# A change to a kernel

A Trainium2 kernel in raw Bass. Each change is traced through the code before it is run; then its result is given, and at the end why.

## The inputs

From the reference program:

~~~python
kernel_name = 'mk_dlrm_tower_d1_rec_r8_5e5980'
~~~

The reference program's inputs, by name, type and shape:

~~~text
r_dense_features: float32 [2048, 128]
ids: int32 [2048, 26]
tbl_0: float32 [1000, 128]
tbl_1: float32 [1250, 128]
tbl_2: float32 [12500, 128]
tbl_3: float32 [125000, 128]
tbl_4: float32 [1000, 128]
tbl_5: float32 [1000, 128]
tbl_6: float32 [12500, 128]
tbl_7: float32 [1250, 128]
tbl_8: float32 [1000, 128]
tbl_9: float32 [12500, 128]
tbl_10: float32 [12500, 128]
tbl_11: float32 [12500, 128]
tbl_12: float32 [1250, 128]
tbl_13: float32 [1000, 128]
tbl_14: float32 [12500, 128]
tbl_15: float32 [1250, 128]
tbl_16: float32 [12500, 128]
tbl_17: float32 [1000, 128]
tbl_18: float32 [12500, 128]
tbl_19: float32 [1250, 128]
tbl_20: float32 [1250, 128]
tbl_21: float32 [1250, 128]
tbl_22: float32 [1250, 128]
tbl_23: float32 [1000, 128]
tbl_24: float32 [1250, 128]
tbl_25: float32 [1000, 128]
W_top1: float32 [607, 512]
b_top1: float32 [512]
W_top2: float32 [512, 256]
b_top2: float32 [256]
W_top3: float32 [256, 1]
~~~

## The kernel

This version passes the check below. Parts that the changes do not touch are left out, as marked.

~~~python
from contextlib import ExitStack
import concourse.bass as bass
from concourse import mybir
P = 128
ALU = mybir.AluOpType
ACT = mybir.ActivationFunctionType
F32 = mybir.dt.float32
I32 = mybir.dt.int32
U32 = mybir.dt.uint32
# ... lines 10 to 16 stand in the diff
    F = len(tables)
    N = F + 1
    H1, H2 = w1.shape[1], w2.shape[1]
    M1, M2 = H1 // P, H2 // P
    PAIRS = N * (N - 1) // 2
    R = 2 * P
    ROUNDS = B // R
    assert D == P and B % (2 * R) == 0 and w1.shape[0] == 2 * D + PAIRS and N == VECTORS
    PASSES = ROUNDS // 2
# ... lines 26 to 36 left out
    NP = 32
    PAIR = 2 * N
    SLOT = 64
    assert QS * SLOT == 2 * 512 and PAIR <= SLOT
    NR = N - len(SPREAD)
    groups = [list(range(a, min(a + 4, NR))) for a in range(0, NR, 4)]
    NG = len(groups)
    X = len(SPREAD)
    V = tables[SPREAD[0] - 1].shape[0]
    KP = 125
    KH = 4
    KT = [tables[f - 1].shape[0] // KP for f in SPREAD]
    T0 = [sum(KT[:n]) for n in range(X + 1)]
    LONG, SHORT = max(KT), min(KT)
# ... lines 51 to 57 stand in the diff
    H = H0[X]
    RING = 4
    NB = 3
    LOADS = X // NB
    assert X == 9 and NG == 5 and H % RING == 0 and X % NB == 0 and LOADS % 2 == 1
    with ExitStack() as ctx:
        def sb(name, shape, dt=F32):
            return ctx.enter_context(nc.sbuf_tensor(name, shape, dt))
        def ps(name, shape):
            return ctx.enter_context(nc.psum_tensor(name, shape, F32))
        def sem(name):
            return ctx.enter_context(nc.semaphore(name))
        ident = sb("ident", [P, P])
        idx_sb = sb("idx_sb", [P, 4, NR - 1], I32)
        idx = [idx_sb[:, v] for v in range(4)]
        rows = [sb(f"rows{u}", [P, NR, D]) for u in range(2)]
        vecs = [sb(f"vecs{s}", [P, 2, P, NP]) for s in range(2)]
        inter = sb("inter", [P, JG, P])
        x_hi = sb("x_hi", [P, JG + 1, R], F32R)
        x_lo = sb("x_lo", [P, JG + 1, R], F32R)
# ... lines 78 to 82 left out
        h1_sb = sb("h1_sb", [P, M1, R])
        h2_sb = h1_sb[:, 0:M2, :]
        w_dense1, w_dense2 = [w2_sb[:, m * (M1 // 2):(m + 1) * (M1 // 2), :].rearrange("p m n -> p (m n)") for m in range(2)]
        assert (M1 // 2) * H2 == H1
        ids_sb = [sb(f"ids_sb{n}", [P, NB, R], I32) for n in range(2)]
        ids_first = w2_sb[:, 0:NB, :].bitcast(I32)
        assert H2 == R and LOADS == 3
        y_wide = sb("y_wide", [P, 2 * R])
        y_sb = y_wide[0:1].rearrange("p (r n) -> p r n", r=2)
        unread = y_wide[64:P, 0:448]
        row_of_i = [inter[:, n, 0:kt].bitcast(I32) for n, kt in enumerate((LONG, SHORT))]
# ... lines 94 to 100 stand in the diff
        onehot = [sb(f"onehot{n}", [P, KH, R], F32R) for n in range(RING)]
        W_PIECES = ((0, 2), (4, 5), (2, 4))
        FIRST_W, DENSE_W, LAST_W = range(X, X + 3)
        PIECES = [*range(X), FIRST_W, DENSE_W, LAST_W]
        N_PIECES = X + len(W_PIECES)
        SIZE = SHORT * D
        assert 8 * SIZE <= 2 * P * NP and SIZE == 2 * H1 == M1 * R and sorted(PIECES) == list(range(N_PIECES))
        def split_count(n):
            return PIECES.index(n) + 1 if n < N_PIECES else n + 1
# ... lines 110 to 124 stand in the diff
            if n == DENSE_W:
                return w_dense1
            return h1_sb[:].rearrange("p m r -> p (m r)")
        late_ps = ps("late_ps", [P, 2, 512])
        row_ps = late_ps[:, 0]
        row_of = {LONG: row_ps[:, 0:LONG], SHORT: row_ps[:, LONG:LONG + SHORT]}
# ... lines 131 to 133 left out
        mlp_ps = [ps(f"mlp_ps{m}", [P, 512])[:, 0:R] for m in range(2)]
        flat_dots_ps = dots_ps[:].rearrange("p s c -> p (s c)")
        end_ps = [turn_ps[1][:, 0:R], turn_ps[2][:, 0:R], flat_dots_ps[:, 0:R], flat_dots_ps[:, 512:512 + R]]
        assert M1 == len(end_ps)
        first_h2_sb, end_h2_sb = [rows[0][:, a:a + M2 * R // D, :].rearrange("p s d -> p (s d)").rearrange("p (m r) -> p m r", r=R)
                                  for a in (M2 * R // D, 0)]
        ident_set = sem("ident_set")
        ident_made = sem("ident_made")
        rows_counted = sem("rows_counted")
        rows_cast = sem("rows_cast")
        ids_in = [sem(f"ids_in{n}") for n in range(2)]
        ids_first_in = sem("ids_first_in")
# ... lines 146 to 152 stand in the diff
        lo_made = sem("lo_made")
        pads_zero = sem("pads_zero")
        dense_w_in = sem("dense_w_in")
        mlp_w_in = sem("mlp_w_in")
# ... lines 157 to 161 left out
        gathered = [[sem(f"gathered{u}_{k}") for k in range(NG)] for u in range(2)]
        tiles_begun = sem("tiles_begun")
        pauses_begun = sem("pauses_begun")
        pauses_made = sem("pauses_made")
# ... lines 166 to 169 left out
        onehot_used = sem("onehot_used")
        fetched = sem("fetched")
# ... lines 172 to 184 left out
        def groups_of(tiles):
            return (tiles + 2) * NG
        def static(i):
            return isinstance(i, int)
        def items_made(i, r, k=0):
            return i * (2 * X) + (r + 1) * X + k
        def halves_made(i, r, k=0):
            return i * (2 * H) + (r + 1) * H + H0[k]
        def part_buffer(k, h):
            return onehot[(H0[k] + h) % RING]
        def ids_place(r, k):
            return (r + 1 + k // NB) % 2
# ... lines 197 to 202 stand in the diff
            if k in FIRST_TURNS:
                turns.append(("rows", 0, FIRST_TURNS.index(k)))
        for n in range(ROUNDS - 1):
# ... lines 206 to 221 stand in the diff
            kind, a, k = turns[n]
            if kind == "item":
                return fetched, a * X + k + 1
            kk = a * NG + k
            return (vecs_by_dve if kk % 2 else vecs_by_act), kk // 2 + 1
        def written_out(step, last_step):
            step((0, 0), None)
            for i in range(PASSES - 1):
                step((i, 1), (i, 0))
                step((i + 1, 0), (i, 1))
            last_step(PASSES - 1)
        block = ctx.enter_context(nc.Block())
        @block.sync
        def _(sp):
            def load_idx(i, v):
                sp.dma_start(idx[v][:], ids[bass.ds(i * (4 * P) + v * P, P), :]).then_inc(idx_in[v], 16)
            def load_dense(i, v):
                u = v % 2
                sp.dma_start(rows[u][:, 0, :], dense[bass.ds(i * (4 * P) + v * P, P), :]).then_inc(dense_in[u], 16)
            def load_table(n):
                src = tables[SPREAD[n] - 1].rearrange("(p t) d -> p (t d)", t=KT[n])
                for a, b in ((0, 112), (112, KP)):
                    sp.dma_start(staged_piece(n)[a:b], src[a:b]).then_inc(staged[n], 16)
            def load_ids(i, r, n, place=None):
                r, n = r + n // LOADS, n % LOADS
                if not (static(i) and i == 0 and r == -1):
                    done = (r * LOADS + n + LOADS - 2) // LOADS - 1
                    last = (n - 2) % LOADS * NB + NB
                    sp.wait_ge(compared, halves_made(i, done) + H0[last])
                if place is None:
                    place, filled = ids_sb[ids_place(r, n * NB)], ids_in[ids_place(r, n * NB)]
                else:
                    filled = ids_first_in
                src = ids_by_round[bass.ds(i * 2 + r + 1, 1), n * NB * R:(n + 1) * NB * R]
                sp.dma_start(place[:].rearrange("p k n -> p (k n)"), src.to_broadcast([P, NB * R])).then_inc(filled, 16)
# ... lines 257 to 268 left out
            for n in range(8, X):
                sp.wait_ge(lo_made, split_count((n - 8) * 2 + 1))
                load_table(n)
            sp.dma_start(staged_piece(FIRST_W), w1_laid[:, 0:2 * H1]).then_inc(staged[FIRST_W], 16)
# ... lines 273 to 276 left out
            sp.wait_ge(compared, H)
            sp.dma_start(staged_piece(DENSE_W), w1_laid[:, 4 * H1:5 * H1]).then_inc(staged[DENSE_W], 16)
            sp.dma_start(w_dense2, w1[D + PAIRS:2 * D + PAIRS, :]).then_inc(dense_w_in, 16)
            sp.dma_start(small[:], small_laid[:, :]).then_inc(mlp_w_in, 16)
            load_ids(0, -1, 4)
            def load_last_w1():
                sp.wait_ge(lo_made, split_count(FIRST_W))
                sp.dma_start(staged_piece(LAST_W), w1_laid[:, 2 * H1:4 * H1]).then_inc(staged[LAST_W], 16)
# ... lines 285 to 298 stand in the diff
                load_idx(i + 1, v)
            def write_y(i, r):
                sp.wait_ge(y_kept, i * 2 + r + 1)
                sp.dma_start(out[bass.ds((i * 2 + r) * R, R), :].rearrange("t o -> o t"), y_sb[:, r, :]).then_inc(
                    out_written[r], 16)
            def step(now, prev):
                i, r = now
                last = now == (PASSES - 1, 0)
# ... lines 307 to 314 stand in the diff
                    load_last_w1()
                refill(i, r * 2 + 1)
                if not prev:
                    load_w2()
                if not last:
# ... lines 320 to 325 left out
            for r in range(2):
                sp.sem_inc(out_written[r], 16)
            written_out(step, last_step)
            for r in range(2):
                sp.wait_ge(out_written[r], 16 + 16 * PASSES)
            for v in range(2):
                sp.wait_ge(idx_in[v], 16 * (PASSES + 1))
        @block.gpsimd
        def _(pool):
            PAUSES = NR - 1
            def pause(i, v, n):
# ... lines 337 to 343 stand in the diff
                pool.wait_ge(idx_in[v], i * 16 + 16)
                pool.wait_ge(transposed, i * (4 * NG) + groups_of(v - 1))
                pool.sem_inc(tiles_begun, 1)
                for k, group in enumerate(groups):
                    for s in group:
                        if ORDER[s] and not (static(i) and s not in gathered_of(i * 4 + v, k)):
                            f = ORDER[s]
                            nc.gpsimd.indirect_dma_start(
# ... lines 352 to 358 stand in the diff
            pool.memset(ident[:], 1.0).then_inc(ident_set, 1)
            pool.wait_ge(ident_set, 1)
            pool.affine_select(out=ident[:], in_=ident[:], compare_op=ALU.is_equal, fill=0.0, base=0,
                               pattern=[[-1, P]], channel_multiplier=1).then_inc(ident_made, 1)
            for v in range(4):
                gather_tile(0, v)
            with pool.Fori(0, PASSES - 2) as i:
                for v in range(4):
                    gather_tile(i + 1, v)
            for v in range(4):
                gather_tile(PASSES - 1, v)
        @block.tensor
        def _(pe):
            def transpose_rows(i, v, ks):
                u = v % 2
                for k in ks:
                    n_gathers = len([s for s in groups[k] if ORDER[s]])
                    group = gathered_of(i * 4 + v, k)
                    pe.wait_ge(gathered[u][k], i * (32 * n_gathers) + (v // 2 + 1) * 16 * n_gathers
                               - 16 * (len(groups[k]) - len(group)))
                    if k == 0:
                        pe.wait_ge(dense_in[u], i * 32 + (v // 2 + 1) * 16)
                    if turn_of["rows", i * 4 + v, k] >= 3:
                        pe.wait_ge(*taken(turn_of["rows", i * 4 + v, k] - 3))
                    bank = bank_of("rows", i * 4 + v, k)
                    for n, s in enumerate(group):
                        last = pe.transpose(bank[:, n * P:(n + 1) * P], rows[u][:, s, :], ident[:])
                    last.then_inc(transposed, 1)
            def dots(i, v, u, place=dots_ps):
                vs = vecs[v // 2][:, v % 2]
                first = static(i) and i == 0 and v == 0
                if u == 0:
                    end = (i * 4 + v + 1) * NG
# ... lines 392 to 410 stand in the diff
                before = halves_made(i, r, k)
                turn = turn_of["item", i * 2 + r + 1, k]
                bank = turn_ps[turn % 3][:, 0:R]
                for h, (a, n) in enumerate(PARTS[k]):
                    pe.wait_ge(compared, before + h + 1)
                    if h == 0 and turn >= 3:
                        pe.wait_ge(*taken(turn - 3))
                    for t in range(a, a + n):
                        for part in (t_hi, t_lo):
                            last = pe.matmul(bank, part[0:KP, T0[k] + t, :], part_buffer(k, h)[0:KP, t - a, :],
# ... lines 421 to 438 stand in the diff
            def layer1(i, r, *ms):
                parts = i * 8 + (r + 1) * 4
                for m in ms:
                    if m == 0:
                        pe.wait_ge(lo_made, N_PIECES)
                        pe.wait_ge(x_hi_made, parts)
                        if not (static(i) and i == 0 and r == 0):
# ... lines 446 to 448 left out
                    for at in range(3 * (JG + 1)):
# ... lines 450 to 455 left out
                        last = pe.matmul(mlp_ps[m % 2], w[:, jj, m * P:(m + 1) * P], x[:, jj, :],
                                         start=(at == 0), stop=(at == 3 * (JG + 1) - 1))
                    last.then_inc(h1_done, 1)
            def layer2(i, r, m):
                if m == 0:
                    pe.wait_ge(mlp_w_in, 32)
                    pe.wait_ge(relu1_done, i * (2 * M1) + (r + 1) * M1)
                for k in range(M1):
                    last = pe.matmul(mlp_ps[m], w2_sb[:, k, m * P:(m + 1) * P], h1_sb[:, k, :],
                                     start=(k == 0), stop=(k == M1 - 1))
                last.then_inc(h2_done, 1)
            def layer3(i, r, h2_sb=h2_sb):
                pe.wait_ge(relu2_done, i * (2 * M2) + (r + 1) * M2)
                for k in range(M2):
                    last = pe.matmul(mlp_ps[0][0:1], w3_sb[:, k:k + 1], h2_sb[:, k, :],
                                     start=(k == 0), stop=(k == M2 - 1))
                last.then_inc(y_done, 1)
            def end_of_layers(i):
                parts, before = i * 8 + 8, i * (2 * M1) + M1
                pe.wait_ge(x_hi_made, parts - 1)
                pe.wait_ge(x_lo_made, parts - 1)
                pe.wait_ge(inter_by_act, i * (4 * NA) + 3 * NA + PER_UNIT)
                pe.wait_ge(inter_by_dve, i * (4 * ND) + 3 * ND + PER_UNIT)
# ... lines 479 to 488 stand in the diff
                        else:
                            jj, w, x = at - 2 * JG, w_hi, x_lo
                        if m == 0 and at == 0:
# ... lines 492 to 494 left out
                        last = pe.matmul(end_ps[m], w[:, jj, m * P:(m + 1) * P], x[:, jj, :],
                                         start=False, stop=(at == 3 * JG - 1))
                    last.then_inc(h1_done, 1)
                pe.wait_ge(y_kept, i * 2 + 1)
                for ks in (range(M1 - 1), (M1 - 1,)):
                    for m in range(M2):
                        for k in ks:
                            pe.wait_ge(relu1_done, before + k + 1)
                            last = pe.matmul(mlp_ps[m], w2_sb[:, k, m * P:(m + 1) * P], h1_sb[:, k, :],
                                             start=(k == 0), stop=(k == M1 - 1))
                        if M1 - 1 in ks:
                            last.then_inc(h2_done, 1)
                for k in range(M2):
                    pe.wait_ge(relu2_done, i * (2 * M2) + M2 + k + 1)
                    last = pe.matmul(end_ps[0][0:1], w3_sb[:, k:k + 1], end_h2_sb[:, k, :],
                                     start=(k == 0), stop=(k == M2 - 1))
                last.then_inc(y_done, 1)
            def stay_busy(bank, n):
                for _ in range(n):
                    pe.transpose(bank[:, 0:P], ident[:], ident[:])
            pe.sem_inc(transposed, groups_of(0))
            def step(now, prev):
                i, r = now
                v = r * 2
                if prev:
                    transpose_rows(i, v, (0, 1))
                    fetch(i, r, 0)
                    transpose_rows(i, v, (2, 3, 4))
                    layer1(*prev, 0)
                else:
                    for k in range(X):
                        pe.wait_ge(lo_made, split_count(k))
                        fetch(0, -1, k)
                        if k == 1:
                            pe.wait_ge(ident_made, 1)
                        if k in FIRST_TURNS:
                            transpose_rows(i, v, (FIRST_TURNS.index(k),))
                dots(i, v, 0)
                if not prev:
                    fetch(i, r, 0)
                fetch(i, r, 1)
# ... lines 536 to 538 left out
                    transpose_rows(i, v + 1, (0, 1))
                fetch(i, r, 2)
                dots(i, v, 1)
                if prev:
# ... lines 543 to 552 stand in the diff
                dots(i, v + 1, 1)
                fetch(i, r, 6)
                if prev:
                    layer2(*prev, 1)
                fetch(i, r, 7)
                if prev:
                    layer3(*prev)
# ... lines 560 to 567 stand in the diff
                transpose_rows(i, 3, (0, 1))
                layer1(i, 0, 3)
                transpose_rows(i, 3, (2,))
                layer2(i, 0, 0)
                stay_busy(row_ps, 6)
                transpose_rows(i, 3, (3,))
                stay_busy(row_ps, 4)
# ... lines 575 to 580 stand in the diff
            a, n = groups[k][0], len(gathered_of(i * 4 + v, k))
            eng.wait_ge(transposed, groups_of(i * 4 + v) + k + 1)
            copy(vecs[v // 2][:, v % 2, :, a:a + n],
                 bank_of("rows", i * 4 + v, k)[:, 0:n * P].rearrange("p (f b) -> p b f", f=n)).then_inc(done, 1)
        def products_of(q, a, n, place=dots_ps):
            o = q % 2 * N
            return place[q * 32:q * 32 + N, :, o + a:o + a + n].rearrange("p s j -> p j s")
        def inter_of(u, q, g, a, n):
            return inter[g * 32:g * 32 + N, a:a + n, u * (Q * QS) + q * QS:u * (Q * QS) + (q + 1) * QS]
# ... lines 590 to 592 left out
        def _(act):
            def copy_fetched(i, r, *ks):
                for k in ks:
                    act.wait_ge(onehot_used, halves_made(i, r, k) + len(PARTS[k]))
# ... lines 597 to 604 stand in the diff
                    act.wait_ge(dense_w_sum, 1)
                nc.scalar.copy(piece(n, True), staged_piece(n)).then_inc(hi_made, 1)
            def show(n):
                act.wait_ge(hi_made, split_count(n))
                if n:
                    act.wait_ge(lo_made, split_count(n - 1))
                nc.scalar.copy(shown(n), piece(n, True).bitcast(F32)).then_inc(hi_shown, 1)
            def take_vectors(i, v, *ks):
                for k in ks:
                    assert ((i * 4 + v) * NG + k) % 2 == 0
                    copy_vecs(act, nc.scalar.copy, i, v, k, vecs_by_act)
            def zero_pads(s):
                nc.scalar.copy(vecs[s][:, :, :, N:], inter[:, 0:2, :].rearrange("p t (b o) -> p t b o", o=1).to_broadcast(
                    [P, 2, P, NP - N])).then_inc(pads_zero, 1)
            def take_products(i, v, u, place=dots_ps):
                if u == 0 and not (static(i) and i == 0 and v == 0):
                    act.wait_ge(x_lo_made, i * 8 + v * 2)
                for q in range(Q):
                    act.wait_ge(dots_done, i * (8 * UNITS) + v * 2 * UNITS + u * 2 + q // 2 + 1)
                    for g in range(Q):
                        nc.scalar.copy(inter_of(u, q, g, 0, count[g]),
                                       products_of(q, g * JG, count[g], place)).then_inc(inter_by_act, 1)
            def split_dense(i, v):
                mine = slice((v % 2) * P, (v % 2 + 1) * P)
                nc.scalar.copy(x_hi[:, JG, mine].rearrange("p (h two s) -> p h two s", two=2, s=QS),
                               in_turn(vecs[v // 2][:, v % 2, :, 0])).then_inc(x_hi_made, 1)
            def split_input(i, v, dense_too=True):
# ... lines 632 to 636 left out
                nc.scalar.copy(x_hi[:, 0:JG, mine], inter[:]).then_inc(x_hi_made, 1)
            def rectify1(i, r, *ms):
                for m in ms:
                    if m == 0:
                        act.wait_ge(mlp_w_in, 32)
# ... lines 642 to 651 stand in the diff
                    nc.scalar.activation(h2_sb[:, m, :], mlp_ps[m], ACT.Relu,
                                         bias=b2_sb[:, m:m + 1]).then_inc(relu2_done, 1)
            def step(now, prev):
                i, r = now
                v = r * 2
                if prev:
                    take_vectors(i, v, 0)
                    copy_fetched(i, r, 0)
                    take_vectors(i, v, 2, 4)
                    rectify1(*prev, 0)
                else:
                    split(0)
                    show(0)
                    split(1)
                    show(1)
                    split(2)
                    act.wait_ge(pads_zero, 1)
                    zero_pads(0)
                    for n in range(X):
                        copy_fetched(0, -1, n)
                        if n + 3 < X:
                            split(n + 3)
                        if n + 2 < SHORTS:
                            show(n + 2)
                        if n in FIRST_TURNS[::2]:
                            take_vectors(i, v, FIRST_TURNS.index(n))
                    act.wait_ge(lo_made, split_count(X - 1))
# ... lines 679 to 681 left out
                if not prev:
                    copy_fetched(i, r, 0)
                copy_fetched(i, r, 1)
                if prev:
                    rectify1(*prev, 1)
                else:
                    split(FIRST_W)
                    take_vectors(i, v + 1, 1)
                copy_fetched(i, r, 2)
                take_products(i, v, 1)
                if prev:
                    take_vectors(i, v + 1, 1)
                    rectify1(*prev, 2, 3)
                else:
                    split(DENSE_W)
# ... lines 697 to 706 stand in the diff
                    rectify2(*prev, 0, 1)
                else:
                    split(LAST_W)
                split_input(i, v + 1)
# ... lines 711 to 718 stand in the diff
                take_vectors(i, 3, 1)
                rectify1(i, 0, 3)
                split_input(i, 2)
                act.wait_ge(*taken(turn_of["rows", i * 4 + 3, 0]))
                split_dense(i, 3)
# ... lines 724 to 731 stand in the diff
                for m in range(M2):
                    act.wait_ge(h2_done, i * (2 * M2) + M2 + m + 1)
                    nc.scalar.activation(end_h2_sb[:, m, :], mlp_ps[m], ACT.Relu,
                                         bias=b2_sb[:, m:m + 1]).then_inc(relu2_done, 1)
            written_out(step, last_step)
        @block.vector
        def _(dve):
            def compare(i, r, k, first=0, last=None):
                r, k = r + k // X, k % X
                before = halves_made(i, r, k)
                for h, (a, n) in list(enumerate(PARTS[k]))[first:last]:
                    home = ids_sb[ids_place(r, k)][0:KP, k % NB, :]
                    if r < 0 and k >= (LOADS - 1) * NB:
                        home = ids_first[0:KP, k % NB, :]
                        if h == 0:
                            dve.wait_ge(ids_first_in, 16)
                    elif h == 0:
                        dve.wait_ge(ids_in[ids_place(r, k)], ids_count(i, r, k))
                    if not (static(before) and before + h < RING):
                        dve.wait_ge(onehot_used, before + h - RING + 1)
                    dve.tensor_tensor(
                        part_buffer(k, h)[0:KP, 0:n],
# ... lines 754 to 767 stand in the diff
            for n, kt in enumerate((LONG, SHORT)):
                dve.tensor_copy(row_of[kt], row_of_i[n]).then_inc(rows_cast, 1)
            dve.wait_ge(rows_cast, 2)
            def split(n):
                if n < SHORTS:
                    dve.wait_ge(hi_shown, n + 1)
                else:
                    dve.wait_ge(hi_made, split_count(n))
                dve.tensor_tensor(piece(n, False), staged_piece(n),
                                  shown(n) if n < SHORTS else piece(n, True).bitcast(F32),
                                  ALU.subtract).then_inc(lo_made, 1)
# ... lines 779 to 797 left out
            def take_vectors(i, v, *ks):
                for k in ks:
                    assert ((i * 4 + v) * NG + k) % 2 == 1
                    copy_vecs(dve, dve.tensor_copy, i, v, k, vecs_by_dve)
            def merge_products(i, v, u, place=dots_ps):
                for q in range(Q):
                    dve.wait_ge(inter_by_act, i * (4 * NA) + v * NA + u * PER_UNIT + (q + 1) * Q)
                    dve.sem_inc(quadrants_begun, 1)
                    for g, (c, n) in enumerate(merged):
                        a = c - g * JG
                        dve.copy_predicated(
                            inter_of(u, q, g, a, n),
                            mask[g * 32:g * 32 + N, a:a + n].rearrange("p (j s) -> p j s", s=1).to_broadcast([N, n, QS]),
                            products_of(q, c + SECOND, n, place)).then_inc(inter_by_dve, 1)
            def split_dense(i, v):
# ... lines 813 to 815 left out
                dve.tensor_tensor(turned[1], in_turn(vecs[v // 2][:, v % 2, :, 0]), turned[0].bitcast(F32),
# ... lines 817 to 824 left out
            def keep_y(i, r, bank=mlp_ps[0]):
# ... lines 826 to 828 left out
                dve.tensor_copy(in_turn(y_sb[:, r, :]),
                                bank[0:1].rearrange("p (h two s) -> p h two s", two=2, s=QS)).then_inc(y_kept, 1)
            def step(now, prev):
                i, r = now
                v = r * 2
                if prev:
                    take_vectors(i, v, 1, 3)
                    compare(i, r, 1)
                    compare(i, r, 2)
                else:
                    compare(0, -1, 0)
                    compare(0, -1, 1)
                    split(0)
                    make_mask()
                    for k in range(1, X):
                        split(k)
                        if k + 1 < X:
                            compare(0, -1, k + 1)
# ... lines 847 to 849 left out
                    compare(i, r, 0)
                    compare(i, r, 1)
                merge_products(i, v, 0)
                if not prev:
                    compare(i, r, 2)
# ... lines 855 to 860 stand in the diff
                if prev:
                    take_vectors(i, v + 1, 0)
                else:
                    split(DENSE_W)
                take_vectors(i, v + 1, 2)
                split_input(i, v)
# ... lines 867 to 873 stand in the diff
                compare(i, r, 7)
                merge_products(i, v + 1, 1)
                compare(i, r, 8)
                split_input(i, v + 1)
# ... lines 878 to 890 stand in the diff
                split_input(i, 2)
                split_dense(i, 3)
                take_vectors(i, 3, 4)
                merge_products(i, 3, 0)
# ... lines 895 to 900 left out
INPUTS = ["r_dense_features", "ids", *TABLES, "W_top1", "b_top1", "W_top2", "b_top2", "W_top3"]
def columns_of_pairs():
# ... lines 903 to 909 left out
    assert len({frozenset(p) for p in ((i, j) for (i, _), j in pairs.items())}) == len(pairs) == 351
    return pairs
def lay_out_w1(w1):
    import numpy as np
    n, d = VECTORS, 128
    laid = np.zeros((128, 5, w1.shape[1]), w1.dtype)
    for (i, c), j in columns_of_pairs().items():
        g, jj = divmod(c, 4)
        a, b = sorted((ORDER[i], ORDER[j]))
        laid[32 * g + i, jj] = w1[d + a * n - a * (a + 1) // 2 + b - a - 1]
    laid[:, 4] = w1[:d]
    return laid.reshape(128, -1)
def kernel(**inputs):
# ... lines 923 to 925 left out
    nc = bacc.Bacc("TRN2", target_bir_lowering=False, num_devices=1, dynamic_dma_scratch_size=2048)
    given = {name: np.ascontiguousarray(inputs[name]) for name in INPUTS}
    given["W_top1_laid"] = lay_out_w1(given["W_top1"])
    given["small_laid"] = np.concatenate([given[name].reshape(-1, 128).T for name in ("b_top1", "b_top2", "W_top3")], axis=1)
# ... lines 930 to 936 stand in the diff
    for name, a in given.items():
        arrays[f"in_{name}"] = a
        aps[name] = nc.dram_tensor(f"in_{name}", a.shape, mybir.dt.from_np(a.dtype), kind="ExternalInput").ap()
    batch = aps["r_dense_features"].shape[0]
    out = nc.dram_tensor("out", (batch, 1), F32, kind="ExternalOutput").ap()
    dlrm_tower(nc, aps["r_dense_features"], aps["ids"], aps["ids_by_round"], aps["ids_added"], [aps[t] for t in TABLES], aps["W_top1"],
# ... lines 943 to 945 left out
~~~

## The check

Each version is built for the chip and then run in the instruction-level simulator with its race detector on. The run must end, and the outputs must be finite and agree with the reference within bounds. A version can fail by a data race, a semaphore race, a deadlock, NaN or inf, wrong values, a read of memory that it has not written, or a refusal by the build. The simulator fills memory that was never written with NaN and refuses most reads of bytes that still belong to an earlier tile.

## Change 1, to the kernel above

~~~diff
--- before.py
+++ after.py
@@ -10,7 +10,7 @@
 F32R = mybir.dt.float32r
 VECTORS = 27
 SPREAD = (1, 5, 6, 9, 14, 18, 24, 26, 2)
-ADDED = 25
+ADDED = (22, 25)
 ORDER = [f for f in range(VECTORS) if f not in SPREAD] + list(SPREAD)
 def dlrm_tower(nc, dense, ids, ids_by_round, ids_added, tables, w1, w1_laid, w2, small_laid, out):
     B, D = dense.shape
@@ -51,7 +51,7 @@
     SHORTS = KT.index(LONG)
     assert all(tables[f - 1].shape[0] == KP * KT[n] for n, f in enumerate(SPREAD))
     PARTS = [{8: ((0, 4), (4, 4)), 10: ((0, 3), (3, 3), (6, 2), (8, 2))}[kt] for kt in KT]
-    assert ORDER[NR - 1] == ADDED and tables[ADDED - 1].shape[0] == KP * LONG
+    assert all(tables[f - 1].shape[0] == KP * LONG for f in ADDED) and len(ADDED) * LONG <= T0[3] and LONG <= T0[2]
     ADDED_PARTS = PARTS[KT.index(LONG)]
     LAST_TILES = (2 * ROUNDS - 2, 2 * ROUNDS - 1)
     H0 = [sum(len(p) for p in PARTS[:n]) for n in range(X + 1)]
@@ -94,7 +94,7 @@
         mask_i = inter[:, 2, 0:JG].bitcast(I32)
         mask_f = inter[:, 3, 0:JG]
         t_hi = sb("t_hi", [P, T0[X], D], F32R)
-        with nc.sbuf_tensor("t_added", [P, LONG * D], F32) as t_added:
+        with nc.sbuf_tensor("t_added", [P, len(ADDED) * LONG * D], F32) as t_added:
             pass
         t_lo = sb("t_lo", [P, T0[X], D], F32R)
         mask = sb("mask", [P, JG], I32)
@@ -110,15 +110,16 @@
         def shown(n):
             return dots_ps[0:KP].rearrange("p s c -> p (s c)")
         def piece(n, hi):
-            if n == N_PIECES:
-                return (t_hi if hi else t_lo)[0:KP, 0:LONG].rearrange("p t d -> p (t d)")
+            if n >= N_PIECES:
+                e = n - N_PIECES
+                return (t_hi if hi else t_lo)[0:KP, e * LONG:(e + 1) * LONG].rearrange("p t d -> p (t d)")
             if n < X:
                 return (t_hi if hi else t_lo)[0:KP, T0[n]:T0[n + 1]].rearrange("p t d -> p (t d)")
             a, b = W_PIECES[n - X]
             return (w_hi if hi else w_lo)[:, a:b, :].rearrange("p j n -> p (j n)")
         def staged_piece(n):
-            if n == N_PIECES:
-                return t_added[0:KP]
+            if n >= N_PIECES:
+                return t_added[0:KP, (n - N_PIECES) * LONG * D:(n - N_PIECES + 1) * LONG * D]
             if n < X:
                 at = (n if n < 8 else (n - 8) * 2) * SIZE
                 return vecs[1][:].rearrange("p t b n -> p (t b n)")[0:KP, at:at + KT[n] * D]
@@ -146,7 +147,7 @@
         mask_begun = sem("mask_begun")
         mask_steps = sem("mask_steps")
         staged = [sem(f"staged{n}") for n in range(N_PIECES)]
-        added_in = sem("added_in")
+        added_in = [sem(f"added_in{e}") for e in range(len(ADDED))]
         ids_added_in = sem("ids_added_in")
         hi_made = sem("hi_made")
         hi_shown = sem("hi_shown")
@@ -197,6 +198,9 @@
         def ids_count(i, r, k):
             before = (r + 1) * LOADS + k // NB
             return i * (LOADS * 16) + (before // 2 + 1 - (before > LOADS - 1 and before % 2 == 0)) * 16
+        FROM = 3
+        def soon(i, r):
+            return i * 2 + r >= FROM
         turns = []
         for k in range(X):
             turns.append(("item", 0, k))
@@ -206,16 +210,19 @@
             if n:
                 turns += [("rows", 2 * n, 0), ("rows", 2 * n, 1), ("item", n + 1, 0)]
                 turns += [("rows", 2 * n, k) for k in range(2, NG)]
-                turns += [("item", n + 1, 1), ("item", n + 1, 2), *(("rows", 2 * n + 1, k) for k in range(NG))]
+                turns += [("item", n + 1, 1), ("item", n + 1, 2), ("rows", 2 * n + 1, 0), ("rows", 2 * n + 1, 1)]
+                if n >= FROM:
+                    turns += [("item", n + 1, 3), ("item", n + 1, 4)]
+                turns += [("rows", 2 * n + 1, k) for k in range(2, NG)]
             else:
                 turns += [("item", 1, 0), ("item", 1, 1), ("rows", 1, 0), ("rows", 1, 1), ("item", 1, 2)]
                 turns += [("rows", 1, k) for k in range(2, NG)]
-            turns += [("item", n + 1, k) for k in range(3, X)]
-        turns += [("rows", 2 * ROUNDS - 2, k) for k in range(NG)] + [("item", ROUNDS - 1, X)] + [("rows", 2 * ROUNDS - 1, k) for k in range(NG)]
+            turns += [("item", n + 1, k) for k in range(5 if n >= FROM else 3, X)]
+        turns += [("rows", 2 * ROUNDS - 2, k) for k in range(NG)] + [("item", ROUNDS - 1, X + e) for e in range(len(ADDED))] + [("rows", 2 * ROUNDS - 1, k) for k in range(NG)]
         turn_of = {turn: n for n, turn in enumerate(turns)}
-        assert len(turn_of) == len(turns) == ROUNDS * (X + 2 * NG) + 1
+        assert len(turn_of) == len(turns) == ROUNDS * (X + 2 * NG) + len(ADDED)
         def gathered_of(tile, k):
-            return [s for s in groups[k] if tile not in LAST_TILES or ORDER[s] != ADDED]
+            return [s for s in groups[k] if tile not in LAST_TILES or ORDER[s] not in ADDED]
         def bank_of(*turn):
             return turn_ps[turn_of[turn] % 3]
         def taken(n):
@@ -285,14 +292,15 @@
             def load_w2():
                 sp.wait_ge(lo_made, split_count(DENSE_W))
                 sp.dma_start(w2_sb[:], w2.rearrange("(m p) n -> p m n", p=P)).then_inc(mlp_w_in, 16)
-            def load_added(i):
-                sp.wait_ge(onehot_used, halves_made(i, 0, 2))
-                src = tables[ADDED - 1].rearrange("(p t) d -> p (t d)", t=LONG)
+            def load_added(i, e):
+                sp.wait_ge(onehot_used, halves_made(i, 0, 2 + e))
+                src = tables[ADDED[e] - 1].rearrange("(p t) d -> p (t d)", t=LONG)
                 for a, b in ((0, 112), (112, KP)):
-                    sp.dma_start(t_added[a:b], src[a:b]).then_inc(added_in, 16)
+                    sp.dma_start(t_added[a:b, e * LONG * D:(e + 1) * LONG * D], src[a:b]).then_inc(added_in[e], 16)
             def load_ids_added(i):
                 sp.wait_ge(compared, halves_made(i, 0) + H0[2 * NB])
-                sp.dma_start(ids_sb[ids_place(1, 0)][0:KP, 0, :], ids_added[:, :].to_broadcast([KP, R])).then_inc(ids_added_in, 16)
+                sp.dma_start(ids_sb[ids_place(1, 0)][:, 0:len(ADDED), :].rearrange("p k n -> p (k n)"),
+                             ids_added[:, :].to_broadcast([P, len(ADDED) * R])).then_inc(ids_added_in, 16)
             def refill(i, v):
                 sp.wait_ge(transposed, i * (4 * NG) + groups_of(v + 1))
                 load_dense(*((i, v + 2) if v < 2 else (i + 1, v - 2)))
@@ -307,8 +315,9 @@
                 load_ids(i, r, 2)
                 refill(i, r * 2)
                 if last:
-                    load_added(i)
+                    load_added(i, 0)
                     load_ids_added(i)
+                    load_added(i, 1)
                 else:
                     load_ids(i, r, 3)
                 if not prev:
@@ -337,7 +346,7 @@
                 if static(i) and i == 0 and v == 0 and n == 0:
                     pool.wait_ge(ident_made, 1)
                 else:
-                    pool.wait_ge(pauses_made, i * (4 * PAUSES) + v * PAUSES + n - (static(i) and i * 4 + v == LAST_TILES[1]))
+                    pool.wait_ge(pauses_made, i * (4 * PAUSES) + v * PAUSES + n - (len(ADDED) if static(i) and i * 4 + v == LAST_TILES[1] else 0))
                 pool.sem_inc(pauses_begun, 1)
                 pool.memset(unread, 0.0).then_inc(pauses_made, 1)
             def gather_tile(i, v):
@@ -352,7 +361,8 @@
                                 out=rows[v % 2][:, s, :], out_offset=None, in_=tables[f - 1][:, :],
                                 in_offset=bass.IndirectOffsetOnAxis(ap=idx[v][:, s - 1:s].bitcast(U32), axis=0),
                             ).then_inc(gathered[v % 2][k], 16)
-                            pause(i, v, s - 1)
+                            left_out = len([f for f in ORDER[:s] if static(i) and i * 4 + v in LAST_TILES and f in ADDED])
+                            pause(i, v, s - 1 - left_out)
             for n, kt in enumerate((LONG, SHORT)):
                 pool.iota(row_of_i[n], pattern=[[1, kt]], base=0, channel_multiplier=kt).then_inc(rows_counted, 1)
             pool.iota(mask_i, pattern=[[-1, JG]], base=0, channel_multiplier=1).then_inc(mask_begun, 1)
@@ -392,19 +402,19 @@
                     pe.wait_ge(vecs_by_act, (end + 1) // 2)
                     pe.wait_ge(vecs_by_dve, end // 2)
                     if v % 2 == 0:
-                        pe.wait_ge(fetched, items_made(i, v // 2) + (i * 4 + v in LAST_TILES))
+                        pe.wait_ge(fetched, items_made(i, v // 2) + (len(ADDED) if i * 4 + v in LAST_TILES else 0))
                     if first:
                         pe.wait_ge(pads_zero, 2)
                 if place is last_dots_ps:
-                    pe.wait_ge(fetched, items_made(i, v // 2) + 1)
+                    pe.wait_ge(fetched, items_made(i, v // 2) + len(ADDED))
                 elif not (first and u == 0):
                     pe.wait_ge(inter_by_act, i * (4 * NA) + v * NA + u * PER_UNIT)
                     pe.wait_ge(inter_by_dve, i * (4 * ND) + v * ND + u * PER_UNIT)
                 for h in range(2):
                     for n in range(QS):
                         b = u * UNITS * 2 * QS + h * 2 * QS + n * 2
-                        last = pe.matmul(place[h * 64:h * 64 + 64, n, 0:PAIR],
-                                         vs[:, b:b + 2, :].rearrange("p b f -> p (b f)"), vs[:, b:b + 2, 0:N],
+                        last = pe.matmul(place[h * 64:h * 64 + NP + N, n, 0:PAIR],
+                                         vs.rearrange("p b f -> p (b f)")[:, b * NP:b * NP + NP + N], vs[:, b:b + 2, 0:N],
                                          start=True, stop=True)
                     last.then_inc(dots_done, 1)
             def fetch(i, r, k):
@@ -421,18 +431,18 @@
                                              start=(t == 0 and part is t_hi),
                                              stop=(t == KT[k] - 1 and part is t_lo))
                     last.then_inc(onehot_used, 1)
-            def fetch_added(i):
-                before = halves_made(i, 1)
-                turn = turn_of["item", ROUNDS - 1, X]
+            def fetch_added(i, e):
+                before = halves_made(i, 1) + e * len(ADDED_PARTS)
+                turn = turn_of["item", ROUNDS - 1, X + e]
                 bank = turn_ps[turn % 3][:, 0:R]
-                pe.wait_ge(lo_made, split_count(N_PIECES))
+                pe.wait_ge(lo_made, split_count(N_PIECES + e))
                 for h, (a, n) in enumerate(ADDED_PARTS):
                     pe.wait_ge(compared, before + h + 1)
                     if h == 0:
                         pe.wait_ge(*taken(turn - 3))
                     for t in range(a, a + n):
                         for part in (t_hi, t_lo):
-                            last = pe.matmul(bank, part[0:KP, t, :], onehot[(before + h) % RING][0:KP, t - a, :],
+                            last = pe.matmul(bank, part[0:KP, e * LONG + t, :], onehot[(before + h) % RING][0:KP, t - a, :],
                                              start=(t == 0 and part is t_hi),
                                              stop=(t == LONG - 1 and part is t_lo))
                     last.then_inc(onehot_used, 1)
@@ -479,10 +489,8 @@
                 for m in range(M1):
                     for n, (w, x) in enumerate(((w_hi, x_hi), (w_lo, x_hi), (w_hi, x_lo))):
                         pe.matmul(end_ps[m], w[:, JG, m * P:(m + 1) * P], x[:, JG, :], start=(n == 0), stop=False)
-                layer2(i, 0, 1)
+                layer3(i, 0, first_h2_sb)
                 for m in range(M1):
-                    if m == 1:
-                        layer3(i, 0, first_h2_sb)
                     for at in range(3 * JG):
                         if at < 2 * JG:
                             jj, w, x = at // 2, (w_hi, w_lo)[at % 2], x_hi
@@ -543,10 +551,15 @@
                     transpose_rows(i, v + 1, (0, 1))
                     layer1(*prev, 2)
                     layer1(*prev, 3)
+                if soon(i, r):
+                    fetch(i, r, 3)
+                    fetch(i, r, 4)
                 transpose_rows(i, v + 1, (2, 3, 4))
-                fetch(i, r, 3)
+                if not soon(i, r):
+                    fetch(i, r, 3)
                 dots(i, v + 1, 0)
-                fetch(i, r, 4)
+                if not soon(i, r):
+                    fetch(i, r, 4)
                 if prev:
                     layer2(*prev, 0)
                 fetch(i, r, 5)
@@ -560,8 +573,9 @@
                 fetch(i, r, 8)
             def last_step(i):
                 transpose_rows(i, 2, range(NG))
-                fetch_added(i)
+                fetch_added(i, 0)
                 layer1(i, 0, 0)
+                fetch_added(i, 1)
                 dots(i, 2, 0)
                 layer1(i, 0, 1, 2)
                 dots(i, 2, 1)
@@ -575,6 +589,7 @@
                 transpose_rows(i, 3, (4,))
                 dots(i, 3, 0)
                 dots(i, 3, 1, last_dots_ps)
+                layer2(i, 0, 1)
                 end_of_layers(i)
             written_out(step, last_step)
         def copy_vecs(eng, copy, i, v, k, done):
@@ -597,8 +612,8 @@
                     nc.scalar.copy(vecs[(r + 1) % 2][:, :, :, NR + k],
                                    bank_of("item", i * 2 + r + 1, k)[:, 0:R].rearrange("p (t b) -> p t b", t=2)).then_inc(fetched, 1)
             def split(n):
-                if n == N_PIECES:
-                    act.wait_ge(added_in, 32)
+                if n >= N_PIECES:
+                    act.wait_ge(added_in[n - N_PIECES], 32)
                 else:
                     act.wait_ge(staged[n], 32 if n < X else 16)
                 if n == DENSE_W:
@@ -642,10 +657,10 @@
                     act.wait_ge(h1_done, i * (2 * M1) + r * M1 + m + 1)
                     nc.scalar.activation(h1_sb[:, m, :], mlp_ps[m % 2], ACT.Relu,
                                          bias=b1_sb[:, m:m + 1]).then_inc(relu1_done, 1)
-            def copy_added(i):
-                act.wait_ge(onehot_used, halves_made(i, 1) + len(ADDED_PARTS))
-                nc.scalar.copy(vecs[1][:, :, :, NR - 1],
-                               bank_of("item", ROUNDS - 1, X)[:, 0:R].rearrange("p (t b) -> p t b", t=2)).then_inc(fetched, 1)
+            def copy_added(i, e):
+                act.wait_ge(onehot_used, halves_made(i, 1) + (e + 1) * len(ADDED_PARTS))
+                nc.scalar.copy(vecs[1][:, :, :, ORDER.index(ADDED[e])],
+                               bank_of("item", ROUNDS - 1, X + e)[:, 0:R].rearrange("p (t b) -> p t b", t=2)).then_inc(fetched, 1)
             def rectify2(i, r, *ms, h2_sb=h2_sb):
                 for m in ms:
                     act.wait_ge(h2_done, i * (2 * M2) + r * M2 + M2)
@@ -697,10 +712,17 @@
                 if now == (PASSES - 1, 0):
                     split(N_PIECES)
                 split_input(i, v)
+                if now == (PASSES - 1, 0):
+                    split(N_PIECES + 1)
+                if soon(i, r):
+                    copy_fetched(i, r, 3, 4)
                 take_vectors(i, v + 1, 3)
-                copy_fetched(i, r, 3)
+                if not soon(i, r):
+                    copy_fetched(i, r, 3)
                 take_products(i, v + 1, 0)
-                copy_fetched(i, r, 4, 5)
+                if not soon(i, r):
+                    copy_fetched(i, r, 4)
+                copy_fetched(i, r, 5)
                 take_products(i, v + 1, 1)
                 copy_fetched(i, r, 6)
                 if prev:
@@ -711,8 +733,9 @@
                 copy_fetched(i, r, 7, 8)
             def last_step(i):
                 take_vectors(i, 2, 0, 2, 4)
-                copy_added(i)
+                copy_added(i, 0)
                 rectify1(i, 0, 0)
+                copy_added(i, 1)
                 take_products(i, 2, 0)
                 rectify1(i, 0, 1, 2)
                 take_products(i, 2, 1)
@@ -724,8 +747,8 @@
                 take_vectors(i, 3, 3)
                 take_products(i, 3, 0)
                 take_products(i, 3, 1, last_dots_ps)
+                rectify2(i, 0, 0, 1, h2_sb=first_h2_sb)
                 split_input(i, 3, False)
-                rectify2(i, 0, 0, 1, h2_sb=first_h2_sb)
                 for m in range(M1):
                     act.wait_ge(h1_done, i * (2 * M1) + M1 + m + 1)
                     nc.scalar.activation(h1_sb[:, m, :], end_ps[m], ACT.Relu, bias=b1_sb[:, m:m + 1]).then_inc(relu1_done, 1)
@@ -754,14 +777,14 @@
                         home.rearrange("p (o r) -> p o r", o=1).to_broadcast([KP, n, R]),
                         row_of[KT[k]][0:KP, a:a + n].rearrange("p (t o) -> p t o", o=1).to_broadcast([KP, n, R]),
                         ALU.is_equal).then_inc(compared, 1)
-            def compare_added(i):
-                before = halves_made(i, 1)
+            def compare_added(i, e):
+                before = halves_made(i, 1) + e * len(ADDED_PARTS)
                 dve.wait_ge(ids_added_in, 16)
                 for h, (a, n) in enumerate(ADDED_PARTS):
                     dve.wait_ge(onehot_used, before + h - RING + 1)
                     dve.tensor_tensor(
                         onehot[(before + h) % RING][0:KP, 0:n],
-                        ids_sb[ids_place(1, 0)][0:KP, 0:1, :].to_broadcast([KP, n, R]),
+                        ids_sb[ids_place(1, 0)][0:KP, e:e + 1, :].to_broadcast([KP, n, R]),
                         row_of[LONG][0:KP, a:a + n].rearrange("p (t o) -> p t o", o=1).to_broadcast([KP, n, R]),
                         ALU.is_equal).then_inc(compared, 1)
             dve.wait_ge(rows_counted, 2)
@@ -855,6 +878,8 @@
                     take_vectors(i, v + 1, 0)
                     split(FIRST_W)
                 compare(i, r, 3)
+                if soon(i, r):
+                    compare(i, r, 4)
                 if not prev:
                     sum_dense_weights()
                 merge_products(i, v, 1)
@@ -867,7 +892,10 @@
                 if now == (PASSES - 1, 0):
                     split(N_PIECES)
                 take_vectors(i, v + 1, 4)
-                compare(i, r, 4)
+                if now == (PASSES - 1, 0):
+                    split(N_PIECES + 1)
+                if not soon(i, r):
+                    compare(i, r, 4)
                 compare(i, r, 5)
                 merge_products(i, v + 1, 0)
                 compare(i, r, 6)
@@ -878,13 +906,14 @@
                 if not prev:
                     split(LAST_W)
                 if now == (PASSES - 1, 0):
-                    compare_added(i)
+                    compare_added(i, 0)
                 else:
                     compare(i, r, 9)
                 if prev:
                     keep_y(*prev)
             def last_step(i):
                 take_vectors(i, 2, 1, 3)
+                compare_added(i, 1)
                 merge_products(i, 2, 0)
                 merge_products(i, 2, 1)
                 take_vectors(i, 3, 0, 2)
@@ -930,7 +959,7 @@
     ids = given["ids"]
     given["ids"] = np.concatenate([ids, ids[:256]])[:, [f - 1 for f in ORDER[1:VECTORS - len(SPREAD)]]]
     by_item = ids[:, [f - 1 for f in SPREAD]]
-    given["ids_added"] = ids[-256:, ADDED - 1].reshape(1, 256)
+    given["ids_added"] = ids[-256:, [f - 1 for f in ADDED]].T.reshape(1, -1)
     given["ids_by_round"] = by_item.reshape(-1, 256, len(SPREAD)).transpose(0, 2, 1).reshape(-1, len(SPREAD) * 256)
     given = {name: np.ascontiguousarray(a) for name, a in given.items()}
     arrays, aps = {}, {}
~~~

### Trace

1. The hunks in order.
- ADDED becomes (22, 25); the size assert is replaced.
- `t_added` doubles in width, over the addresses where `t_lo` then starts.
- `piece` and `staged_piece` take an e for n >= N_PIECES.
- `added_in` becomes a list of two semaphores.
- FROM and `soon` are new; `turns` moves items 3 and 4 earlier for rounds n >= 3 and has two added items; `gathered_of` drops two features.
- SP: `load_added(i, e)`; `load_ids_added` writes two rows of `ids_sb` on all partitions; the calls run added 0, ids, added 1.
- Pool: `pause` counts leave out two in the last tiles.
- PE: `dots` waits for two added items, and its matmul covers NP + N columns; `fetch_added(i, e)`; `layer2` and `layer3` move at the end; `step` has early fetches 3 and 4.
- ACT: `split`, `copy_added(i, e)`, early `copy_fetched`, `rectify2` moved.
- DVE: `compare_added(i, e)`, early `compare` 4, `split(N_PIECES + 1)` before `compare(i, r, 5)`.
- Host: `ids_added` becomes one row of 512.

2. Indices. The features outside SPREAD are 0, 3, 4, 7, 8, 10, 11, 12, 13, 15, 16, 17, 19, 20, 21, 22, 23, 25, so NR = 18, ORDER[15] = 22 and ORDER[17] = 25. Groups 3 and 4 are [12..15] and [16, 17]. In the last tiles they become [12, 13, 14] and [16], both prefixes, so `copy_vecs` with `a, n` still names the right columns. `transpose_rows` subtracts 16 for each of the two groups, matching one missing gather in each.

3. Pauses, PAUSES = 17. In tile LAST_TILES[0], s = 14 gives n = 13, s = 15 is skipped, and s = 16 has left_out 1, so n = 14. That tile makes 15 pauses. The next tile subtracts 2 from v * 17, which is that same count. The chain is contiguous.

4. Storage under `t_added`. With SIZE = SHORT * D and pieces 0..7 in separate SIZE slots, while KT holds both 8 and 10, the printed layout fits eight tables of 8 and one of 10: T0[2] = 16, T0[3] = 24. Added 0 lies on `t_lo` tiles 0..9, and its load waits for items 0 and 1 used. Added 1 lies on tiles 10..19, and its load waits for `halves_made(i, 0, 3)`, items 0..2 used, which frees tiles 0..23. The matching `t_hi` tiles are written only after `added_in[e]`, so they are ordered by the same wait. No overlap with a live reader.

5. Turns for n >= 3. The list reads item 1, item 2, rows 0, rows 1, item 3, item 4, rows 2, 3, 4, item 5. PE issues `fetch` 1, 2, `transpose_rows` (0, 1), `fetch` 3, 4, `transpose_rows` (2, 3, 4), then `fetch` 5. Same order. Item 3 needs item 2 taken, item 4 needs rows 0 (DVE), rows 2 needs rows 1 (ACT), rows 3 needs item 3. ACT copies item 3 after `split_input` and, in the last full step, after both added splits. That makes the added splits a dependency worth following.

6. Ring of four for the early `compare` 4. Its halves are relative 8 and 9 with two parts per item, and they need halves 4 and 5 used, which is `fetch` 2. PE issues that before `dots(i, v, 1)` and before anything that needs DVE's later `merge_products(i, v, 1)`. The early compare does not block.

7. Does added 1 arrive before DVE needs it? At now == (PASSES - 1, 0), SP runs `load_added(i, 0)`, `load_ids_added(i)`, `load_added(i, 1)` in program order. The middle call begins with `sp.wait_ge(compared, halves_made(i, 0) + H0[2 * NB])`. With NB = 3 this asks for H0[6], that is, items 0..5 of this round compared. With the sizes of step 4 that is base + 12. SP's waits block everything behind them in its stream, so the DMA of added 1 is not issued until `compared` reaches base + 12.

8. DVE in the same step. This round's item 0 was compared as `compare(i, r, 9)` in the previous step; items 1 and 2 follow at the start, then 3, then 4 because `soon` holds once this step's round is at least 3. That makes `compared` = base + H0[5] = base + 10. Next come `merge_products(i, v, 1)`, `take_vectors`, `split_input(i, v)`, `split(N_PIECES)`, `take_vectors(i, v + 1, 4)`, then `split(N_PIECES + 1)`, and only after it `compare(i, r, 5)`, which would raise `compared` to base + 12.

9. What DVE's `split(N_PIECES + 1)` waits for: `dve.wait_ge(hi_made, split_count(n))`, equal to N_PIECES + 2. Only ACT's `split(N_PIECES + 1)` makes that increment, after `act.wait_ge(added_in[n - N_PIECES], 32)`. Only the two DMAs of `load_added(i, 1)` raise `added_in[1]`. So DVE waits for ACT, ACT for SP's DMA, SP for `compared` at base + 12, and that comes from DVE behind its own wait. Could another increment fill `compared`? `compare_added` also increments it but stands later on DVE. The cycle is closed.

10. Does it depend on sizes or on timing? H0[6] > H0[5] for any PARTS, and if `soon` were false `compare` 4 would also stand behind the split. PE stalls as well: rows 3 need item 3 copied, and ACT copies it after its added split. DVE's preceding `take_vectors(i, v + 1, 4)` needs rows 4, so DVE may already stop there, equally before `compare` 5. The previous call order, with the single added load before the ids load, had no such link.

11. The remaining places. The `dots` output spans 59 partitions from 0 or 64, matching 59 stationary columns; columns 27..31 of each vector are pads set by `zero_pads`, and `first` waits for `pads_zero`. The ids DMA copies 512 values to a two-row slice of R = 256 each, and `.T.reshape(1, -1)` gives feature-major order as `e:e + 1` reads it. `copy_added` writes columns 15 and 17. PE's moved `layer2(i, 0, 1)` precedes `layer3`, and ACT's `rectify2` precedes `split_input(i, 3, False)`. The left-out lines do not stand between the calls of the cycle.

12. Weighing. Operand shapes, turn order, pause counts and storage reuse close. The cycle SP, `compared`, DVE, `hi_made`, ACT, `added_in[1]` occurs on every schedule in the last full step, before any output comparison. The forecast is a deadlock.

Verdict before the run: it deadlocks (chance of passing: 3 in 100).

### Result

The version deadlocked.

~~~text
DeadlockException: Deadlock detected!
simulate(): machine quiescent with 19 timeline(s) still parked — deadlock:
  core 0 I-1515: parked on SemWait { wait: SyncWait { sync_type: semaphore, id: 152, ant_name: Some("transposed"), wait_mode: sem_ge_imm, wait_value: Some(80), wait_reg: None }, receive_overhead_ns: 8 }
  core 0 I-186: parked on SemWait { wait: SyncWait { sync_type: semaphore, id: 155, ant_name: Some("compared"), wait_mode: sem_ge_imm, wait_value: Some(152), wait_reg: None }, receive_overhead_ns: 0 }
  core 0 I-4724: parked on SemWait { wait: SyncWait { sync_type: semaphore, id: 157, ant_name: Some("fetched"), wait_mode: sem_ge_imm, wait_value: Some(67), wait_reg: None }, receive_overhead_ns: 29 }
  core 0 I-6235: parked on SemWait { wait: SyncWait { sync_type: semaphore, id: 122, ant_name: Some("added_in1"), wait_mode: sem_ge_imm, wait_value: Some(32), wait_reg: None }, receive_overhead_ns: 8 }
[cut]
~~~

## Trying a fix

Step 9 found this cycle. `compared` at 152 is SP's wait, 3 * 40 + 20 + 12; `added_in1` at 32 is ACT's; `fetched` at 67 is PE's, for item 3 of round 7. Only DVE or Pool asks `transposed` for 80. The message is cut. Issuing `load_added(i, 1)` first breaks it.

~~~diff
--- before.py
+++ after.py
@@ -317,6 +317,6 @@
                 if last:
                     load_added(i, 0)
+                    load_added(i, 1)
                     load_ids_added(i)
-                    load_added(i, 1)
                 else:
                     load_ids(i, r, 3)
~~~

The second load then waits only for `onehot_used` at 146, which `fetch` 2 reaches before either added split. ACT and DVE can pass, `compare(i, r, 5)` brings `compared` to 152, and the ids follow before `compare_added(i, 0)`. No count or storage changes. The remaining risk is a fault in the never-reached `last_step`, where the changed `dots` operands, bank turns and moved layers meet left-out lines; the printed ones close. Chance of passing: 87 in 100.

The patched version passed the check.

The run confirms the order for the simulator; the patched version was not run on a chip. The swap cures the fault, and the printed lines show nothing given up.

"Only DVE or Pool asks `transposed` for 80" is false: SP's `refill(i, r * 2 + 1)` also asks 60 + 20 = 80, though SP is parked before it. The moved layers and narrower `dots` output passed with the rest; no run tested them alone.

## Why change 1 failed

A stream's wait holds back every later instruction in it, so a load must not stand behind a count that another engine raises only after it has waited for that load, directly or through other engines. The rule comes from the order of the calls and the waits in the code. The cycle uses counts only, so a chip would hang too (not run). Before the change, one added load stood ahead of the ids load.

The trace in hindsight. The forecast was right; steps 7 to 9 decided it. Step 10 also foresaw PE's stall, and by the printed lines DVE stops at `take_vectors(i, v + 1, 4)`, before the split that step 9 follows. Either stop lies ahead of `compare(i, r, 5)`. The cycle of the run therefore goes from DVE over `transposed` to PE and over `fetched` to ACT; step 12, and the sentence that step 9 found this cycle, name instead the `hi_made` wait, which DVE does not reach. The patched version keeps the turn order, pause counts and narrower `dots` output, and passed with them.

To carry over. When a load is placed behind a call that waits on a compute count, check whether the engine that raises this count must first consume that load, directly or through other engines.
